# Transformer block with weight folding, LoRA attention and gated expert layer

A Trainium2 kernel in raw Bass, and a series of changes to it. Each change is traced through the code, then its result is given.

Four stages run in turn on the same five engine programs: a fold of the QKV weights, attention over 16 units of 128 tokens, a fold of the feed-forward weights, and the feed-forward pass with its routing. Operands are split into a high part, written by a scalar-engine copy to `F32R`, and a low part, the remainder that the vector engine or GpSimd subtracts; a product is then, in most places, the sum of three matmul passes in PSUM. In attention the units are pipelined on the tensor engine: while unit `u` is projected, the `BESIDE` table issues scores for unit `u - 1` and values for unit `u - 2`. All order between engines comes from explicit semaphores, with counts attached to the producing instruction and waits such as `wait_ge(pt_low, 2 * v + b + 1)`.

## The inputs

The reference program's inputs, by name, type and shape:

~~~text
x: float32 [32, 64, 1024]
itok_B_0_2: int32 [32]
itok_B_0_7: int32 [32]
L0_cond_W: float32 [1024, 1024]
L0_cond_lora_A: float32 [5, 1024, 32]
L0_cond_lora_B_w: float32 [1024, 32]
L0_attn_w_qkv: float32 [1536, 1024]
L0_attn_b_qkv: float32 [1536]
L0_attn_w_o: float32 [1024, 1024]
L0_attn_b_o: float32 [1024]
L0_cond2_W: float32 [1024, 1024]
L0_cond2_Wr: float32 [8, 1024]
L0_cond2_A: float32 [8, 16, 1024]
L0_cond2_B: float32 [8, 1024, 16]
L0_ffn_W_base: float32 [1024, 1024]
L0_ffn_b_base: float32 [1024]
L0_ffn_W_router: float32 [8, 1024]
L0_ffn_A: float32 [8, 16, 1024]
L0_ffn_B: float32 [8, 1024, 16]
~~~

## The kernel

This version passes the check below. Parts that the changes do not touch are left out, as marked.

~~~python
import numpy as np
import concourse.bass as bass
from concourse import mybir
from collections import namedtuple
from contextlib import ExitStack
F32 = mybir.dt.float32
F32R = mybir.dt.float32r
BF16 = mybir.dt.bfloat16
I32 = mybir.dt.int32
ALU = mybir.AluOpType
ACT = mybir.ActivationFunctionType
AX = mybir.AxisListType
P = 128
BATCH, SEQ, D = 32, 64, 1024
TOK = BATCH * SEQ
UNITS = TOK // P
BPU = P // SEQ
KT = D // P
HEADS, KVH, HD = 32, 8, 32
GRP = HEADS // KVH
QUADS = KVH // 4
QKV = (HEADS + 2 * KVH) * HD
QK = (HEADS + KVH) * HD
BANK = 512
NCH = QKV // BANK
LAB, LR = 5, 32
EXP, ER = 8, 16
ERS = EXP * ER
GATED = EXP + ERS
FOUT = D + GATED
FCOLS = FOUT + GATED
FCH = 256
SCALE = float(HD) ** -0.5
LORA_SCALE = 0.5
MOE_SCALE = 2.0
LANG_BIAS = 5.0
HALF = KT // 2
def need(engine, semaphore, value):
    if isinstance(value, int) and value <= 0:
        return
    engine.wait_ge(semaphore, value)
Programs = namedtuple("Programs", "sync scalar gpsimd vector tensor")
def build(nc, a):
    with ExitStack() as ctx:
        names = {}
        def sem(name):
            if name not in names:
                names[name] = ctx.enter_context(nc.semaphore(name))
            return names[name]
        a = dict(a, attn=nc.dram_tensor("attn_scratch", (UNITS, P, KT * P), F32, kind="Internal").ap())
        psum = ctx.enter_context(nc.psum_tensor("psum", [P, 8, BANK], F32))
        with ExitStack() as shared:
            _, lb1_h = (shared.enter_context(nc.sbuf_tensor(n, shape, dt)) for n, shape, dt in (
                ("slots_0_1", [P, 2, D], F32), ("lb_h", [P, KT, P], F32R)))
        ring = ctx.enter_context(nc.sbuf_tensor("ring", [P, 4, D], F32))
        with ExitStack() as shared:
            _, x1, x1_out, a_raw, index = (shared.enter_context(nc.sbuf_tensor(n, shape, dt)) for n, shape, dt in (
                ("x_place", [P, 2, D], F32), ("x1", [P, D], F32), ("x1_out", [P, D], F32),
                ("a_raw", [P, BPU, KT, LR], F32), ("index", [1, BATCH], I32)))
        with ExitStack() as shared:
            _, wo_raw = (shared.enter_context(nc.sbuf_tensor(n, shape, F32)) for n, shape in (
                ("c_h_place", [P, 4, D]), ("wo_raw", [P, 2, D])))
        c = ctx.enter_context(nc.sbuf_tensor("c_high_low", [P, 2, 2, KT, FCH], F32R))
# ... lines 64 to 74 left out
            def _(sp):
                for stage in (folding1, attend, folding2, forward):
                    stage.sync(sp)
            @block.scalar
            def _(act):
                for stage in (folding1, attend, folding2, forward):
                    stage.scalar(act)
            @block.gpsimd
            def _(pool):
                for stage in (folding1, attend, folding2, forward):
                    stage.gpsimd(pool)
            @block.vector
            def _(dve):
                for stage in (folding1, attend, folding2, forward):
                    stage.vector(dve)
            @block.tensor
            def _(pe):
                for stage in (folding1, attend, folding2, forward):
                    stage.tensor(pe)
def halves(c, b):
    flat = c[:, b, :, :].rearrange("p k c -> p (k c)")
    return flat[:, 0:D], flat[:, D:2 * D]
def by_tile(flat):
    return flat.rearrange("p (k t) -> p k t", k=KT)
class Fold:
    TILES = KT + 1
    GROUP = 3
    SETS = ((0, 1, 2), (5, 6, 7))
    FIRST = 4
    def __init__(self, sem, tag, psum, ring, c, odd, w_dram, c_dram, lb_dram, last_width,
                 w_raw, w_h, w_l, lb_h, lb_l, out_h, out_l, lora_h, lora_l, sums=None):
        self.psum, self.ring, self.c, self.c_h, self.c_l, self.odd = psum, ring, c, c[:, 0, :, :, :], c[:, 1, :, :, :], odd
        self.w_dram, self.c_dram, self.lb_dram, self.last_width = w_dram, c_dram, lb_dram, last_width
        self.w_raw, self.w_h, self.w_l, self.lb_h, self.lb_l = w_raw, w_h, w_l, lb_h, lb_l
        self.out_h, self.out_l, self.lora_h, self.lora_l = out_h, out_l, lora_h, lora_l
        self.chunks = c_dram.shape[0]
        self.sums = sums
        if sums is not None:
            self.copied, self.summed = sem(f"{tag}_copied"), sem(f"{tag}_summed")
        self.lr = lb_dram.shape[2]
        self.narrow = 4 * self.lr == P
        self.high_cols = 3 * self.lr if self.narrow else P
        self.lb_raw = ring[:, 3, 0:KT * self.lr].rearrange("p (k r) -> p k r", k=KT)
        self.lb_loaded, self.lb_high, self.lb_low = sem(f"{tag}_lb_loaded"), sem(f"{tag}_lb_high"), sem(f"{tag}_lb_low")
        self.w_loaded = [sem(f"{tag}_w_loaded{k}") for k in range(KT)]
        self.w_high, self.w_low = sem(f"{tag}_w_high"), sem(f"{tag}_w_low")
        self.chunk_loaded = [sem(f"{tag}_chunk_loaded{h}") for h in range(2)]
        self.chunk_high, self.chunk_low = sem(f"{tag}_chunk_high"), sem(f"{tag}_chunk_low")
        self.done = sem(f"{tag}_tile_done")
        self.w_free = sem(f"{tag}_w_free")
        self.out_high, self.out_low = sem(f"{tag}_out_high"), sem(f"{tag}_out_low")
    def later_chunks(self, engine, step):
        pairs = (self.chunks - 2) // 2
        if pairs > 1:
            with engine.Fori(0, pairs) as j:
                step(j, 1, FCH, False)
                step(j + 1, 0, FCH, False)
        for ch in range(2 * pairs + 1 if pairs > 1 else 1, self.chunks):
            last = ch == self.chunks - 1
            step(ch // 2, ch % 2, self.last_width if last else FCH, last)
    def buffer(self, e):
        return (e + self.odd) % 2
    def half(self, h):
        return slice(h * HALF, (h + 1) * HALF)
    def raw_chunk(self, h):
        return self.ring[:, h, :].rearrange("p (k c) -> p k c", k=HALF)
    def first_ps(self, i):
        return self.psum[:, i % self.FIRST, i // self.FIRST * FCH:(i // self.FIRST + 1) * FCH] if i < KT else self.psum[:, self.FIRST, 0:FCH]
    def tile(self, e, i, width, last):
        return self.sums[:, i % self.GROUP, 0:width] if last and self.sums is not None else self.tile_ps(e, i, width)
    def tile_ps(self, e, i, width):
        return self.psum[:, self.SETS[(e + i // self.GROUP) % 2][i % self.GROUP], 0:width]
    def load_chunk(self, sp, ch, h):
        sp.dma_start(self.raw_chunk(h), self.c_dram[bass.ds(ch, 1), :, self.half(h), :].rearrange("o p k c -> (o p) k c")).then_inc(self.chunk_loaded[h], 16)
    def load_next_chunk(self, sp, ch):
        for h in range(2):
            sp.wait_ge(self.chunk_low, 2 * ch - 1 + h)
            self.load_chunk(sp, ch, h)
    def load_w(self, sp, k):
        sp.dma_start(self.w_raw[k], self.w_dram[:, k, :]).then_inc(self.w_loaded[k], 16)
    def load_lora(self, sp):
        sp.dma_start(self.lb_raw, self.lb_dram).then_inc(self.lb_loaded, 16)
    def high_half(self, act, ch, e, h):
        act.wait_ge(self.chunk_loaded[h], 16 * (ch + 1))
        act.activation(self.c_h[:, self.buffer(e), self.half(h), :], self.raw_chunk(h), ACT.Copy).then_inc(self.chunk_high, 1)
    def high_chunk(self, act, ch, e):
        for h in range(2):
            self.high_half(act, ch, e, h)
    def high_w(self, act, k):
        act.wait_ge(self.w_loaded[k], 16)
        act.activation(self.w_h[:, k, :], self.w_raw[k], ACT.Copy).then_inc(self.w_high, 1)
    def high_lora(self, act):
        act.wait_ge(self.lb_loaded, 16)
        act.wait_ge(self.w_low, KT)
        for r in range(0, self.high_cols, self.lr):
            last = act.activation(self.lb_h[:, :, r:r + self.lr], self.lb_raw, ACT.Copy)
        last.then_inc(self.lb_high, 1)
    def high_out(self, act, i, j, e, width, src):
        dst = self.out_h(i, j, e, width) if i < KT else self.lora_h(j, e, width)
        act.activation(dst, src, ACT.Copy).then_inc(self.out_high, 1)
    def copy_side(self, act, ch, e, i, width):
        act.wait_ge(self.done, ch * self.TILES + i + 1)
        if i >= self.GROUP:
            act.wait_ge(self.out_low, ch * self.TILES + i + 1 - self.GROUP)
        act.activation(self.sums[:, i % self.GROUP, 0:width], self.tile_ps(e, i, 2 * width)[:, width:2 * width], ACT.Copy).then_inc(self.copied, 1)
    def high_first(self, act):
        for i in range(self.TILES):
            act.wait_ge(self.done, i + 1 + (self.FIRST if i < self.FIRST else 0))
            if self.FIRST <= i < KT:
                act.wait_ge(self.out_low, i - self.FIRST + 1)
            self.high_out(act, i, 0, 0, FCH, self.first_ps(i))
    def high_later(self, act, beside_last, before_end=None):
        def step(j, e, width, last):
            ch = 2 * j + e
            for i in range(self.TILES):
                if last and before_end and i == self.TILES - self.GROUP:
                    before_end()
                if last and self.sums is not None:
                    if i % self.GROUP == 0:
                        for n in range(i, i + self.GROUP):
                            self.copy_side(act, ch, e, n, width)
                    act.wait_ge(self.summed, i + 1)
                else:
                    act.wait_ge(self.done, ch * self.TILES + i + 1)
                self.high_out(act, i, j, e, width, self.tile(e, i, width, last))
                if i == 0:
                    if last:
                        beside_last(act)
                    else:
                        self.high_chunk(act, ch + 1, 1 - e)
        self.later_chunks(act, step)
    def low_half(self, dve, ch, e, h):
        dve.wait_ge(self.chunk_high, 2 * ch + h + 1)
        high = self.c_h[:, self.buffer(e), self.half(h), :]
        dve.tensor_tensor(self.c_l[:, self.buffer(e), self.half(h), :], self.raw_chunk(h), high.bitcast(F32), ALU.subtract).then_inc(self.chunk_low, 1)
    def low_chunk(self, dve, ch, e):
        for h in range(2):
            self.low_half(dve, ch, e, h)
    def low_lora(self, dve):
        dve.wait_ge(self.lb_high, 1)
# ... lines 215 to 221 left out
        dve.tensor_tensor(low, self.lb_raw, high, ALU.subtract).then_inc(self.lb_low, 1)
    def low_out(self, dve, i, j, e, width, src):
        pairs = [(self.out_l(i, j, e, width), self.out_h(i, j, e, width), src)] if i < KT else self.lora_l(j, e, width, src)
        for lo, hi, part in pairs:
            last = dve.tensor_tensor(lo, part, hi.bitcast(F32), ALU.subtract)
        last.then_inc(self.out_low, 1)
    def low_first(self, dve):
        for i in range(self.TILES):
            dve.wait_ge(self.out_high, i + 1)
            self.low_out(dve, i, 0, 0, FCH, self.first_ps(i))
    def low_later(self, dve, before_end=None):
        def step(j, e, width, last):
            ch = 2 * j + e
            for i in range(self.TILES):
                if last and before_end and i == self.TILES - self.GROUP:
                    before_end()
                if last and self.sums is not None and i % self.GROUP == 0:
                    for n in range(i, i + self.GROUP):
                        self.add_up(dve, e, n, width)
                dve.wait_ge(self.out_high, ch * self.TILES + i + 1)
                self.low_out(dve, i, j, e, width, self.tile(e, i, width, last))
                if i == 0 and not last:
                    self.low_chunk(dve, ch + 1, 1 - e)
        self.later_chunks(dve, step)
    def add_up(self, dve, e, i, width):
        dve.wait_ge(self.copied, i + 1)
        total = self.sums[:, i % self.GROUP, 0:width]
        dve.tensor_tensor(total, self.tile_ps(e, i, width), total, ALU.add).then_inc(self.summed, 1)
    def low_w(self, dve, k):
        dve.wait_ge(self.w_high, k + 1)
        dve.tensor_tensor(self.w_l[:, k, :], self.w_raw[k], self.w_h[:, k, :].bitcast(F32), ALU.subtract).then_inc(self.w_low, 1)
    def products(self, pe, out, i, k, e, width, start, only=None, beside=False):
        cols = slice(i * P, (i + 1) * P)
        sh, sl = (self.w_h[:, k, cols], self.w_l[:, k, cols]) if i < KT else (self.lb_h[:, k, :], self.lb_l[:, k, :])
        ch, cl = (c[:, self.buffer(e), k, 0:width] for c in (self.c_h, self.c_l))
        if beside:
            both = self.c[:, :, self.buffer(e), k, 0:width]
            passes = ((sh, both, out), (sl, ch, out[:, 0:width]))
        elif i == KT and self.narrow:
            passes = ((sh, ch, out), (sl, cl, out))
        else:
            passes = ((sh, ch, out), (sh, cl, out), (sl, ch, out))
        for n in range(len(passes)) if only is None else (only,):
            stationary, moving, to = passes[n]
            mm = pe.matmul(to, stationary, moving, start=start and n == 0, stop=k == KT - 1 and n == len(passes) - 1, skip_group_check=True)
        if k == KT - 1 and n == len(passes) - 1:
            mm.then_inc(self.done, 1)
        return mm
    def first(self, pe, k):
# ... lines 271 to 279 left out
    def first_lora(self, pe):
        pe.wait_ge(self.lb_low, 1)
        for k in range(KT):
            self.products(pe, self.first_ps(KT), KT, k, 0, FCH, k == 0)
    def later(self, pe):
        def step(j, e, width, last):
            ch = 2 * j + e
            for g in range(0, self.TILES, self.GROUP):
                for k in range(KT):
                    if g == 0 and k % HALF == 0:
                        pe.wait_ge(self.chunk_low, 2 * ch + k // HALF + 1)
                    for i in range(g, g + self.GROUP):
                        if k == 0 and not (isinstance(ch, int) and ch == 1 and g == 0):
                            pe.wait_ge(self.out_low, ch * self.TILES + i + 1 - 2 * self.GROUP)
                        beside = last and self.sums is not None
                        mm = self.products(pe, self.tile_ps(e, i, 2 * width if beside else width), i, k, e, width, k == 0, beside=beside)
                    if last and g + self.GROUP == self.TILES and k < KT - 1:
                        mm.then_inc(self.w_free, 1)
        self.later_chunks(pe, step)
def fold_qkv(nc, a, sem, keep, psum, ring, c, lb_h):
    def sb(name, shape, dt=F32R, stack=keep):
        return stack.enter_context(nc.sbuf_tensor(name, shape, dt))
    with nc.sbuf_tensor("w_raw", [P, KT, D], F32) as raw:
# ... lines 303 to 310 left out
    def part(p1, end):
        def columns(i, j, e, w):
            if isinstance(j, int) and 2 * j + e == chunks - 1:
                return end[:, i, 0:w]
            return p1[:, bass.ds(2 * j + e, 1), i, :].rearrange("p o c -> p (o c)")
        return columns
    def up(j, e, w):
        return pb[:, bass.ds((2 * j + e) * FCH, w)]
    def low_rows(j, e, w, src):
        r = slice(LR, 2 * LR)
        out = up(j, e, w)[r]
        return [(out, out, src[r])]
# ... lines 323 to 326 left out
def folding_qkv(fold, begin_next):
    def sync(sp):
# ... lines 329 to 332 left out
        fold.load_lora(sp)
        def step(j, e, width, last):
            fold.load_next_chunk(sp, 2 * j + e)
        fold.later_chunks(sp, step)
# ... lines 337 to 345 left out
    def gpsimd(pool):
        pass
# ... lines 348 to 356 left out
    def tensor(pe):
        for k in range(KT):
            fold.first(pe, k)
        fold.first_lora(pe)
        fold.later(pe)
    return Programs(sync, scalar, gpsimd, vector, tensor)
def load_unit(sp, sem, a, ring, u, half):
    cols = slice(half * HALF * P, (half + 1) * HALF * P)
    sp.dma_start(ring[:, 3, cols], a["x_t"][bass.ds(u, 1), :, half * HALF:(half + 1) * HALF, :]
                 .rearrange("o p k t -> (o p) (k t)")).then_inc(sem(f"x_in{half}"), 16)
def attention(nc, a, sem, keep, psum, ring, c_h, c_l, a_raw, index, fold1, fold2):
    def sb(name, shape, dt=F32):
        return keep.enter_context(nc.sbuf_tensor(name, shape, dt))
# ... lines 370 to 377 left out
    NH = HEADS + KVH
# ... lines 379 to 418 left out
    def k_tiles():
        return keys[:, :].rearrange("p (n t) -> p n t", t=SEQ)
    def q_ps(turn, at, n):
        return t_ps[:, turn, at * P:(at + n) * P].rearrange("p (n b t) -> p n b t", n=n, b=BPU)
    def diag(vb, b, h):
        flat = vb[h * SEQ:(h + 1) * SEQ, b, :, :, :, :].rearrange("p q j c d -> p q (j c d)")
        return flat.rearrange("p q (m d) -> p q m d", d=HD)[:, :, h:h + 7:6, :]
    TURNS = [(0, ["k0", "k1", 0, 1]), (1, [2, 3, 4, 5]), (0, [6, 7])]
# ... lines 427 to 434 left out
    def ks(half):
        return slice(half * HALF, (half + 1) * HALF)
    def sync(sp):
        def load_x(u):
            for half in range(2):
                need(sp, x_low, 2 * u + half - 1)
                load_unit(sp, sem, a, ring, u, half)
        def load_a(u):
            need(sp, a_low, u)
            for b in range(BPU):
                lab = sp.value_load(index[0:1, bass.ds(u * BPU + b, 1)], min_val=0, max_val=LAB - 1)
                sp.dma_start(a_raw[:, b, :, :], a["lora_a"][bass.ds(lab, 1), :, :, :].rearrange("o p k r -> (o p) k r")).then_inc(a_in, 16)
# ... lines 447 to 469 left out
        for half in range(2):
            load_unit(sp, sem, a, ring, 0, half)
        sp.wait_ge(fold1.done, fold1.TILES * (fold1.chunks - 1))
        sp.dma_start(index[:, :], a["labeler"]).then_inc(index_in, 16)
        sp.wait_ge(index_in, 16)
        load_a(0)
        sp.wait_ge(fold1.done, fold1.TILES * fold1.chunks)
        for dst, src in consts:
            sp.dma_start(dst, src).then_inc(const_in, 16)
# ... lines 479 to 482 left out
    def high_x(act, u, half):
        act.wait_ge(x_in[half], 16 * (u + 1))
        need(act, half_done, 2 * u + half - 1)
        act.activation(x_h[:, ks(half), :], x_raw[:, ks(half), :], ACT.Copy).then_inc(x_high, 1)
    def high_a(act, u):
        act.wait_ge(a_in, 32 * (u + 1))
        need(act, low_done, u)
        act.activation(a_h[:, :, :].rearrange("p k (b r) -> p b k r", b=BPU), a_raw[:, :, :, :], ACT.Copy).then_inc(a_high, 1)
    def begin(act):
        high_x(act, 0, 0)
        high_a(act, 0)
        high_x(act, 0, 1)
    def scalar(act):
        def queries(v, turn, at, n0, n1):
            return act.activation(q_h[:, :, n0:n1, :].rearrange("p b n t -> p n b t"), q_ps(turn, at, n1 - n0), ACT.Copy)
        def values_out(w, b):
            act.wait_ge(pv_done, 2 * w + b + 1)
            if b == 0:
                need(act, stored, 16 * w)
            act.activation(attn[:, :, b, :], s_ps[:, b, :].rearrange("p (k t) -> p k t", k=KT), ACT.Copy).then_inc(pv_out, 1)
        def probs_high(w, b):
            act.wait_ge(pt_done, 2 * w + b + 1)
            act.activation(pt_h[:, :, :, :, :].rearrange("p q j g t -> p q (j g t)"), t_ps[:, :, :], ACT.Copy).then_inc(pt_high, 1)
        def exp_scores(v, b, sums):
            act.wait_ge(s_sub, 2 * v + b + 1)
            if sums:
# ... lines 509 to 514 left out
        def step(u, main, score, value, nxt):
# ... lines 516 to 518 left out
            if score:
                act.wait_ge(qkv_out, v + 1)
                act.activation(v_hl[:, 0, :, :, :, :].rearrange("p q j h d -> p (q j h d)"), qkv[:, QK:QKV], ACT.Copy).then_inc(v_high, 1)
            if value:
                if score and not main:
# ... lines 524 to 535 left out
            if score:
                act.wait_ge(qk_t, 3 * v + 1)
                need(act, k_low, v)
                act.activation(keys[:, :], t_ps[:, 0, 0:QUADS * P], ACT.Copy).then_inc(k_out, 1)
                queries(v, 0, 2, 0, 2).then_inc(qk_high, 1)
                act.wait_ge(qk_t, 3 * v + 2)
                queries(v, 1, 0, 2, 6).then_inc(qk_high, 1)
                act.wait_ge(k_out, v + 1)
                for c in range(4):
                    act.activation(k_h[:, :, :, c, :].rearrange("p q b t -> p (q b) t"), k_tiles(), ACT.Copy, scale=hmask[:, c:c + 1]).then_inc(k_high, 1)
                act.wait_ge(qk_t, 3 * v + 3)
                queries(v, 0, 0, 6, 8).then_inc(qk_high, 1)
# ... lines 548 to 566 left out
            if main:
# ... lines 568 to 572 left out
                act.wait_ge(low_t, u + 1)
                act.activation(lows[:, :], low_ps, ACT.Copy).then_inc(low_high, 1)
            if nxt:
                high_a(act, u + 1)
# ... lines 577 to 581 left out
        act.activation(mask_r[:, :], mask_f[:, 0:BANK], ACT.Copy)
        act.activation(mask_l[:, :], mask_f[:, BANK:BANK + P], ACT.Copy).then_inc(mask_ready, 1)
        fold2.high_chunk(act, 0, 0)
        steps(act, step)
    def gpsimd(pool):
        def split_x(u, half):
            pool.wait_ge(x_high, 2 * u + half + 1)
            pool.tensor_tensor(x_l[:, ks(half), :], x_raw[:, ks(half), :], x_h[:, ks(half), :].bitcast(F32), ALU.subtract).then_inc(x_low, 1)
        def split_a(u):
            pool.wait_ge(a_high, u + 1)
            pool.tensor_tensor(a_l[:, :, :].rearrange("p k (b r) -> p b k r", b=BPU), a_raw[:, :, :, :],
                               a_h[:, :, :].bitcast(F32).rearrange("p k (b r) -> p b k r", b=BPU), ALU.subtract).then_inc(a_low, 1)
        def normalise(v, b):
            pool.wait_ge(s_inv, 2 * v + b + 1)
            rows = prob[:, b, :, :, :].rearrange("p g c k -> p (g c) k")
            pool.tensor_tensor(rows, rows, sinv[:, b, :, :].rearrange("p g c -> p (g c)").unsqueeze(2).to_broadcast([P, 2 * KVH, SEQ]),
                               ALU.mult).then_inc(s_norm, 1)
# ... lines 599 to 616 left out
        split_x(0, 1)
        pool.wait_ge(fold1.done, fold1.TILES * fold1.chunks)
        pool.memset(vb_h[:, :, :, :, :, :].bitcast(F32), 0.0).then_inc(vb_zero, 1)
        pool.memset(vb_l[:, :, :, :, :, :].bitcast(F32), 0.0).then_inc(vb_zero, 1)
        steps(pool, step)
    def vector(dve):
        def rotate(v, part):
            pairs = qkv[:, 0:QK].rearrange("p (h i two) -> p h i two", i=HD // 2, two=2)
            for n, (dst, table) in enumerate(((roped[:, :, :, part], (cos, sin)[part]), (rot_t[:, part, :, :], (sin, cos)[part]))):
                last = dve.tensor_tensor(dst, pairs[:, :, :, n], table[:, :].unsqueeze(1).to_broadcast([P, NH, HD // 2]), ALU.mult)
            last.then_inc((rot_re, rot_im)[part], 1)
        def probs_low(w, b):
            dve.wait_ge(pt_high, 2 * w + b + 1)
            dve.tensor_tensor(pt_l[:, :, :, :, :].rearrange("p q j g t -> p q (j g t)"), t_ps[:, :, :],
                              pt_h[:, :, :, :, :].bitcast(F32).rearrange("p q j g t -> p q (j g t)"), ALU.subtract).then_inc(pt_low, 1)
        def queries(v, turn, at, n0, n1):
            dve.tensor_tensor(q_l[:, :, n0:n1, :].rearrange("p b n t -> p n b t"), q_ps(turn, at, n1 - n0),
                              q_h[:, :, n0:n1, :].bitcast(F32).rearrange("p b n t -> p n b t"), ALU.subtract).then_inc(qk_low, 1)
        def flat(b):
            return prob[:, b, :, :, :].rearrange("p g c k -> p (g c) k")
        def row(t, b):
            return t[:, b, :, :].rearrange("p g c -> p (g c)")
        def inverse_sum(v, b, summed=False):
            dve.wait_ge(s_exp, 2 * v + b + 1)
            if not summed:
# ... lines 642 to 644 left out
        def step(u, main, score, value, nxt):
# ... lines 646 to 673 left out
            if score:
# ... lines 675 to 700 left out
                less_max(0)
                if main:
                    less_max(1)
                    inverse_sum(v, 0, True)
                else:
                    fold2.low_w(dve, 5)
                    inverse_sum(v, 0)
                    fold2.low_w(dve, 6)
                    less_max(1)
            if score and main:
                inverse_sum(v, 1)
            if main:
                dve.wait_ge(low_high, u + 1)
                rows = slice(2 * LR, 3 * LR)
                dve.tensor_tensor(lows[rows, :], low_ps[rows, :], lows[rows, :].bitcast(F32), ALU.subtract).then_inc(low_ready, 1)
                dve.wait_ge(qkv_done, u + 1)
                need(dve, v_high, u)
                need(dve, v_low, u)
                need(dve, rot_im, u)
                dve.wait_ge(const_in, 16 * len(consts))
                for n in range(NCH):
                    to, bias = (t[:, n * BANK:(n + 1) * BANK].rearrange("p (o c) -> p o c", o=2) for t in (qkv, b_bc))
                    dve.tensor_tensor(to, out[n] if n < NCH - 1 else psum[:, 2:4, 0:FCH], bias, ALU.add).then_inc(bank_out if n < NCH - 1 else qkv_out, 1)
        fold2.low_chunk(dve, 0, 0)
        steps(dve, step)
    def tensor(pe):
        PASSES = ((x_h, w_h), (x_h, w_l), (x_l, w_h))
        def moving(w, n, k):
            chunks, end = w
            return chunks[:, 2 * n:2 * n + 2, k, :] if n < 2 else chunks[:, 4, k, :] if n == 2 else end[:, k, :]
        def parts(k):
            every = range(len(PASSES))
            if k == 0:
                return [[(n, p) for n in pieces for p in every] for pieces in ((0,), (1,), (2, 3))]
            if k < KT - 1:
                return [[(n, p) for n in range(4)] for p in every]
            rest = [[(n, p) for n in range(3)] for p in every]
            return [[(3, p) for p in every] + rest[0]] + rest[1:]
        def project(u, k, part):
# ... lines 740 to 743 left out
            if isinstance(u, int) and u == 0 and part == 0:
                pe.wait_ge(fold1.out_low, (fold1.chunks - 1) * fold1.TILES + max(k + 1, 2 * fold1.GROUP))
            for n, p in parts(k)[part]:
                first = k == 0 and p == 0
# ... lines 748 to 754 left out
                if k == KT - 1 and n == 3 and p == len(PASSES) - 1:
                    mm.then_inc(low_done, 1)
            if k == KT - 1 and part == 0:
                transpose_down(u)
            if k % HALF == HALF - 1 and part == len(PASSES) - 1:
                mm.then_inc(half_done, 1)
        def transpose_qk(v, turns):
            if 0 in turns:
# ... lines 763 to 765 left out
            for turn in turns:
# ... lines 767 to 769 left out
                for at, n in enumerate(tiles):
                    col = (QUADS * GRP + int(n[1]) if isinstance(n, str) else n) * P
                    mm = pe.transpose(t_ps[:, to, at * P:(at + 1) * P], flat[:, col:col + P], ident[:, :])
                mm.then_inc(qk_t, 1)
        def scores(v, b):
            if b == 0:
# ... lines 776 to 780 left out
            for g in range(2):
                pe.matmul(s_ps[:, g, :], mask_l[:, :], mask_r[:, :], start=True, stop=False)
                for q in range(QUADS):
                    o = s_ps[:, g, q * 4 * SEQ:(q + 1) * 4 * SEQ]
                    cols = slice(q * GRP + 2 * g, q * GRP + 2 * g + 2)
                    for n, (qq, kk) in enumerate(((q_h, k_h), (q_h, k_l), (q_l, k_h))):
                        mm = pe.matmul(o, qq[:, b, cols, :].rearrange("p g t -> p (g t)"), kk[:, q, b, :, :].rearrange("p c t -> p (c t)"),
                                       start=False, stop=q == QUADS - 1 and n == 2)
            mm.then_inc(s_done, 1)
        def transpose_p(v, b):
            pe.wait_ge(s_norm, 2 * v + b + 1)
            if b == 1:
                pe.wait_ge(pt_low, 2 * v + 1)
            for q in range(QUADS):
                for j in range(2):
                    for g in range(2):
                        at = (j * 2 + g) * P
                        c = q * 4 + j * 2
                        mm = pe.transpose(t_ps[:, q, at:at + P], prob[:, b, g, c:c + 2, :].rearrange("p c k -> p (c k)"), ident[:, :])
            mm.then_inc(pt_done, 1)
        def attend(v, b):
            pe.wait_ge(pt_low, 2 * v + b + 1)
            if b == 0:
                pe.wait_ge(vb_high, v + 1)
                pe.wait_ge(vb_low, v + 1)
                pe.wait_ge(s_sub, 2 * v + 2)
            n = 0
            for q in range(QUADS):
                for j in range(2):
                    for vv, pp in ((vb_h, pt_h), (vb_h, pt_l), (vb_l, pt_h)):
                        mm = pe.matmul(s_ps[:, b, q * 4 * SEQ:(q + 1) * 4 * SEQ], vv[:, b, q, j, :, :].rearrange("p c d -> p (c d)"),
                                       pp[:, q, j, :, :].rearrange("p g t -> p (g t)"), start=n % 6 == 0, stop=n % 6 == 5)
                        n += 1
            mm.then_inc(pv_done, 1)
        def transpose_down(u):
            if isinstance(u, int) and u == 0:
                pe.wait_ge(const_in, 16 * len(consts))
                pe.wait_ge(mask_ready, 1)
                pe.wait_ge(fold1.out_low, fold1.chunks * fold1.TILES)
            pe.wait_ge(low_copied, u + 1)
            pe.transpose(low_ps, low4[:, :, :].rearrange("p n r -> p (n r)"), ident[:, :]).then_inc(low_t, 1)
        def up(u):
            pe.wait_ge(low_ready, u + 1)
            for n in range(4):
                cols = pb[:, n * BANK:(n + 1) * BANK].rearrange("p (o c) -> p o c", o=2) if n < 2 else pb[:, (n + 2) * FCH:(n + 3) * FCH]
                mm = pe.matmul(out[n], lows[:, :], cols, start=False, stop=True, skip_group_check=True)
            mm.then_inc(qkv_done, 1)
        BESIDE = {(0, 0): [(transpose_p, 2, 0)], (1, 0): [(attend, 2, 0), (transpose_p, 2, 1)],
                  (2, 1): [(attend, 2, 1), (transpose_qk, 1, (0, 1))], (3, 1): [(transpose_qk, 1, (2,))],
                  (4, 0): [(scores, 1, 0)], (5, 1): [(scores, 1, 1)]}
        def last_values():
            v = UNITS - 1
            transpose_p(v, 0)
            fold2.first(pe, KT - 2)
            attend(v, 0)
            fold2.first(pe, KT - 1)
            transpose_p(v, 1)
            pe.wait_ge(pv_out, 2 * v + 1)
            fold2.first_lora(pe)
            attend(v, 1)
        def step(u, main, score, value, nxt):
            if not main and not score:
                last_values()
                return
            for k in range(KT):
                for part in range(3):
# ... lines 847 to 849 left out
                    if main:
                        project(u, k, part)
                if not main and k < KT - 2:
                    if k == 0:
                        pe.wait_ge(qkv_out, UNITS)
                    fold2.first(pe, k)
            if main:
                up(u)
        steps(pe, step)
        pe.wait_ge(pv_out, 2 * UNITS)
    return Programs(sync, scalar, gpsimd, vector, tensor), begin
def fold_ffn(nc, a, sem, keep, psum, ring, c, wo_raw):
    def sb(name, shape, dt=F32R):
        return keep.enter_context(nc.sbuf_tensor(name, shape, dt))
    early = [wo_raw[:, 1, :], ring[:, 0, :], ring[:, 1, :]]
    with nc.sbuf_tensor("w2_raw", [P, KT - len(early), D], F32) as raw:
        w_raw = early + [raw[:, k, :] for k in range(KT - len(early))]
    g_h, g_l = sb("g_h", [P, FOUT]), sb("g_l", [P, FOUT])
    lb_h, lb_l = sb("lb2_h", [P, KT, P]), sb("lb2_l", [P, KT, P])
    spare = sb("spare", [P, (KT - 1) * D - 2 * FOUT - 2 * KT * P], F32)
    sums, spare = spare[:, 0:Fold.GROUP * GATED].rearrange("p (n c) -> p n c", c=GATED), spare[:, Fold.GROUP * GATED:]
    w_h, w_l = sb("w2_h", [P, KT, D]), sb("w2_l", [P, KT, D])
    fr_h, fr_l = sb("fr_h", [P, KT, FCOLS]), sb("fr_l", [P, KT, FCOLS])
    def part(fr):
        return lambda i, j, e, w: fr[:, i, bass.ds((2 * j + e) * FCH, w)] if w == FCH else fr[:, i, FOUT:FCOLS]
    def up(g):
        return lambda j, e, w: g[:, bass.ds((2 * j + e) * FCH, w)]
    fold = Fold(sem, "f2", psum, ring, c, 1, a["w_2"], a["last_t"], a["b2_up"], GATED,
                w_raw, w_h, w_l, lb_h, lb_l, part(fr_h), part(fr_l), up(g_h),
                lambda j, e, w, src: [(up(g_l)(j, e, w), up(g_h)(j, e, w), src)], sums)
    fold.fr_h, fold.fr_l, fold.g_h, fold.g_l, fold.spare, fold.early = fr_h, fr_l, g_h, g_l, spare, len(early)
    return fold
def folding_ffn(fold, begin_next, first_weights):
    def sync(sp):
        def step(j, e, width, last):
            if j > 0:
                fold.load_next_chunk(sp, 2 * j + e)
        fold.later_chunks(sp, step)
    def scalar(act):
        fold.high_first(act)
        fold.high_later(act, begin_next, lambda: first_weights[0](act))
    def gpsimd(pool):
        pass
    def vector(dve):
        fold.low_first(dve)
        fold.low_later(dve, lambda: first_weights[1](dve))
    def tensor(pe):
        fold.later(pe)
    return Programs(sync, scalar, gpsimd, vector, tensor)
WEIGHTS = KT + 3
def weight_slot(n):
    return (n % 4, n // 4 + 1) if n < KT else (2 + n % 2, KT // 4 + 1 + (n - KT) // 2)
# ... lines 902 to 910 left out
def load_attn(sp, sem, a, ring, u, half):
    cols = slice(half * HALF * P, (half + 1) * HALF * P)
    sp.dma_start(ring[:, 3, cols], a["attn"][bass.ds(u, 1), :, cols].rearrange("o p c -> (o p) c")).then_inc(sem(f"at_in{half}"), 16)
def load_tokens(sp, sem, a, ring, u):
    sp.dma_start(ring[:, 2, :], a["x_tok"][bass.ds(u, 1), :, :].rearrange("o p d -> (o p) d")).then_inc(sem("xt_in"), 16)
def feed_forward(nc, a, sem, keep, psum, ring, c_h, c_l, wo_raw, x1, x1_out, fold2):
    def sb(name, shape, dt=F32):
        return keep.enter_context(nc.sbuf_tensor(name, shape, dt))
# ... lines 919 to 958 left out
    FIRST = 4
    ROUTE_STEPS = 13
# ... lines 961 to 971 left out
    def ks(half):
        return slice(half * HALF, (half + 1) * HALF)
    def sync(sp):
# ... lines 975 to 981 left out
        for n in range(WEIGHTS):
            at, times = weight_slot(n)
            if n < 2:
                sp.wait_ge(fold2.done, fold2.TILES * (fold2.chunks - 1))
            elif n < 4:
                sp.wait_ge(fold2.chunk_low, 2 * fold2.chunks - 3 + n)
# ... lines 988 to 1004 left out
    def high_attn(act, u, half):
        act.wait_ge(at_in[half], 16 * (u + 1))
        need(act, wo_done, 2 * u)
        act.activation(at_h[:, ks(half), :], at_raw[:, ks(half), :], ACT.Copy).then_inc(at_high, 1)
    def high_weight(act, n):
        at, times = weight_slot(n)
        act.wait_ge(w_in[at], 16 * times)
        act.activation(weights[n][0], weight_piece(ring, wo_raw, a, n)[0], ACT.Copy).then_inc(w_high, 1)
    def low_weight(dve, n):
        dve.wait_ge(w_high, n + 1)
        dve.tensor_tensor(weights[n][1], weight_piece(ring, wo_raw, a, n)[0], weights[n][0].bitcast(F32), ALU.subtract).then_inc(w_low, 1)
    def high_first(act):
        for n in range(FIRST):
            act.wait_ge(fold2.w_free, n + 1)
            high_weight(act, n)
    def low_first(dve):
        for n in range(FIRST):
            low_weight(dve, n)
    def begin(act):
        for half in range(2):
            high_attn(act, 0, half)
    def scalar(act):
        def gated(v, r):
            act.wait_ge(route_step, (v * 2 + r) * ROUTE_STEPS + 3)
            act.activation(ex[:, :], ex[:, :], ACT.Exp).then_inc(route_exp, 1)
            act.wait_ge(z_t, 2 * v + r + 1)
            act.activation(zt_h[:, :], z_ps[:, 0:P], ACT.Copy).then_inc(z_high, 1)
        def step(u, main, gating, nxt):
            v = u - 1
# ... lines 1034 to 1036 left out
            if main:
                for half in range(2):
                    act.wait_ge(x1_t, 2 * u + half + 1)
                    act.activation(x1t_h[:, ks(half), :].rearrange("p k t -> p (k t)"), x_ps[:, half, :], ACT.Copy).then_inc(x1_high, 1)
                    if not gating:
                        high_weight(act, KT + half)
# ... lines 1043 to 1051 left out
        def split_attn(u, half):
            pool.wait_ge(at_high, 2 * u + half + 1)
            pool.tensor_tensor(at_l[:, ks(half), :], at_raw[:, ks(half), :], at_h[:, ks(half), :].bitcast(F32), ALU.subtract).then_inc(at_low, 1)
        def bias_x(u):
            pool.wait_ge(x_in, 16 * (u + 1))
            pool.tensor_tensor(x_raw, x_raw, bo_bc[:, :], ALU.add).then_inc(x_bias, 1)
# ... lines 1058 to 1071 left out
    def vector(dve):
# ... lines 1073 to 1077 left out
        dve.wait_ge(lang_step, 2)
        dve.tensor_scalar(lang_bias[:, :, :], lang_bias[:, :, :], LANG_BIAS, None, ALU.mult).then_inc(lang_step, 1)
        dve.wait_ge(lang_step, 3)
        for n in range(FIRST, KT):
# ... lines 1082 to 1085 left out
            def link(instruction):
                count[0] += 1
                instruction.then_inc(route_step, 1)
                dve.wait_ge(route_step, steps_before + count[0])
# ... lines 1090 to 1124 left out
        def split_x1(u, half):
            dve.wait_ge(x1_high, 2 * u + half + 1)
            dve.tensor_tensor(x1t_l[:, ks(half), :].rearrange("p k t -> p (k t)"), x_ps[:, half, :],
                              x1t_h[:, ks(half), :].rearrange("p k t -> p (k t)").bitcast(F32), ALU.subtract).then_inc(x1_low, 1)
# ... lines 1129 to 1153 left out
    def tensor(pe):
        def project(u, n, k):
# ... lines 1156 to 1164 left out
            if k == KT - 1:
                mm.then_inc(wo_done, 1)
        def transpose_z(v, r):
            pe.wait_ge(route_step, (v * 2 + r + 1) * ROUTE_STEPS)
            need(pe, z_low, 2 * v + r)
            pe.transpose(z_ps[:, 0:P], z[:, :, :].rearrange("p e r -> p (e r)"), ident[:, :]).then_inc(z_t, 1)
        def second_up(v):
            pe.wait_ge(z_low, 2 * v + 1)
            for n in (2, 0, 1):
# ... lines 1174 to 1177 left out
                if n == 2:
                    mm.then_inc(up_done, 1)
        def last_up(v):
            pe.wait_ge(z_low, 2 * v + 2)
            for n in range(2):
                for s, w in ((zt_h, bf_h), (zt_h, bf_l), (zt_l, bf_h)):
                    mm = pe.matmul(b_ps[:, n, :], s[:, :], w[:, n * BANK:(n + 1) * BANK], start=False, stop=s is zt_l)
                mm.then_inc(base_done, 1)
        def transpose_x1(u, half):
            pe.wait_ge(x1_ready, 2 * u + half + 1)
            need(pe, x1_low, 2 * u - 1 + half)
            for k in range(half * HALF, (half + 1) * HALF):
                at = (k % HALF) * P
                mm = pe.transpose(x_ps[:, half, at:at + P], x1[:, k * P:(k + 1) * P], ident[:, :])
            mm.then_inc(x1_t, 1)
        def forward(u):
            need(pe, route_step, 2 * u * ROUTE_STEPS)
# ... lines 1195 to 1203 left out
            for half in range(2):
# ... lines 1205 to 1209 left out
                if half == 1:
                    mm.then_inc(f_done, 1)
                for n in range(2):
                    for k in range(half * HALF, (half + 1) * HALF):
                        piece(n, k)
        def step(u, main, gating, nxt):
# ... lines 1216 to 1235 left out
            if main:
                transpose_x1(u, 1)
                if isinstance(u, int) and u == 0:
                    pe.wait_ge(fold2.out_low, fold2.chunks * fold2.TILES)
                forward(u)
        pe.wait_ge(consts_in, 16 * len(consts))
        steps(pe, step)
    return Programs(sync, scalar, gpsimd, vector, tensor), begin, (high_first, low_first)
def kernel(**inputs):
# ... lines 1245 to 1248 left out
    tensors = {n: nc.dram_tensor(f"in_{n}", v.shape, mybir.dt.from_np(v.dtype), kind="ExternalInput").ap() for n, v in arrays.items()}
    tensors["out"] = nc.dram_tensor("out", (UNITS, P, D), F32, kind="ExternalOutput").ap()
# ... lines 1251 to 1254 left out
    def by_k(w):
        return w.reshape(KT, P, -1).transpose(1, 0, 2)
    def heads_first(w):
        w = w.reshape(QUADS, 4, GRP, HD, -1)
        return w.transpose(0, 2, 1, 3, 4).reshape(HEADS * HD, -1)
# ... lines 1260 to 1304 left out
~~~

## The check

Each version is built for the chip and then run in the instruction-level simulator with its race detector on. The run must end, and the outputs must be finite and agree with the reference within bounds. A version can fail by a data race (a PSUM bank conflict among them), a semaphore race, a deadlock, NaN or inf, wrong values, a read of memory that it has not written, or a refusal by the build. The simulator fills memory that was never written with NaN and refuses most reads of bytes that still belong to an earlier tile.

## Change 1, to the kernel above

~~~diff
--- before.py
+++ after.py
@@ -713,12 +713,12 @@
                 dve.wait_ge(low_high, u + 1)
                 rows = slice(2 * LR, 3 * LR)
                 dve.tensor_tensor(lows[rows, :], low_ps[rows, :], lows[rows, :].bitcast(F32), ALU.subtract).then_inc(low_ready, 1)
-                dve.wait_ge(qkv_done, u + 1)
                 need(dve, v_high, u)
                 need(dve, v_low, u)
                 need(dve, rot_im, u)
                 dve.wait_ge(const_in, 16 * len(consts))
                 for n in range(NCH):
+                    dve.wait_ge(qkv_done, NCH * u + n + 1)
                     to, bias = (t[:, n * BANK:(n + 1) * BANK].rearrange("p (o c) -> p o c", o=2) for t in (qkv, b_bc))
                     dve.tensor_tensor(to, out[n] if n < NCH - 1 else psum[:, 2:4, 0:FCH], bias, ALU.add).then_inc(bank_out if n < NCH - 1 else qkv_out, 1)
         fold2.low_chunk(dve, 0, 0)
@@ -799,7 +799,7 @@
                         mm = pe.transpose(t_ps[:, q, at:at + P], prob[:, b, g, c:c + 2, :].rearrange("p c k -> p (c k)"), ident[:, :])
             mm.then_inc(pt_done, 1)
         def attend(v, b):
-            pe.wait_ge(pt_low, 2 * v + b + 1)
+            pe.wait_ge(pt_high, 2 * v + b + 1)
             if b == 0:
                 pe.wait_ge(vb_high, v + 1)
                 pe.wait_ge(vb_low, v + 1)
@@ -824,7 +824,8 @@
             for n in range(4):
                 cols = pb[:, n * BANK:(n + 1) * BANK].rearrange("p (o c) -> p o c", o=2) if n < 2 else pb[:, (n + 2) * FCH:(n + 3) * FCH]
                 mm = pe.matmul(out[n], lows[:, :], cols, start=False, stop=True, skip_group_check=True)
-            mm.then_inc(qkv_done, 1)
+                if n != 2:
+                    mm.then_inc(qkv_done, 1)
         BESIDE = {(0, 0): [(transpose_p, 2, 0)], (1, 0): [(attend, 2, 0), (transpose_p, 2, 1)],
                   (2, 1): [(attend, 2, 1), (transpose_qk, 1, (0, 1))], (3, 1): [(transpose_qk, 1, (2,))],
                   (4, 0): [(scores, 1, 0)], (5, 1): [(scores, 1, 1)]}
~~~

The change counts `qkv_done` once per bank, moves the vector engine's wait on it into the bank loop, and makes `attend` wait for `pt_high` instead of `pt_low`. Two things are to be checked: whether each `qkv_done` count awaited covers every `up` matmul into the bank then read, and whether `pt_l` is written by `probs_low` before `attend` multiplies by it.

`NCH` is 1536 // 512 = 3, and `up` issues four matmuls per unit. `if n != 2` leaves increments after n = 0, 1 and 3, three per unit, which matches `NCH * u + n + 1`. The reads of `out[0]` and `out[1]` each follow their own product. The third read, `psum[:, 2:4, 0:FCH]`, needs the 256-column products n = 2 and n = 3. By the Trainium skill's page "TensorE: Matmul & The Clock Gate", matmuls complete in program order, so the third count covers both. This place holds.

`probs_high` raises `pt_high` once `pt_h` is written. Two engines wait for that one count: `probs_low`, which then writes `pt_l`, and now `attend`. The other waits, on `vb_high`, `vb_low` and `s_sub`, count no write of `pt_l`, and the `pt_low` wait in `transpose_p(v, 1)` stands behind `attend(v, 0)`.

In `attend(0, 0)` the product `(vb_h, pt_l)` comes second, after one 256-column matmul, while the vector engine still has 1024 columns of `t_ps` to subtract. The tensor engine reads `pt_l` before its first write, from bytes that do not yet hold it.

Verdict: it reads memory that it has not written, or goes out of bounds.

Result: the version read memory that it had not written, or went out of bounds.

~~~text
RuntimeError: Attempt to read data for sbuf tensor pt_l (id: 67) accessed memory that's potentially conflicting with
  - w_l (line 301, 
~~~

## Change 2, to the kernel above

~~~diff
--- before.py
+++ after.py
@@ -713,12 +713,12 @@
                 dve.wait_ge(low_high, u + 1)
                 rows = slice(2 * LR, 3 * LR)
                 dve.tensor_tensor(lows[rows, :], low_ps[rows, :], lows[rows, :].bitcast(F32), ALU.subtract).then_inc(low_ready, 1)
-                dve.wait_ge(qkv_done, u + 1)
                 need(dve, v_high, u)
                 need(dve, v_low, u)
                 need(dve, rot_im, u)
                 dve.wait_ge(const_in, 16 * len(consts))
                 for n in range(NCH):
+                    dve.wait_ge(qkv_done, NCH * u + n + 1)
                     to, bias = (t[:, n * BANK:(n + 1) * BANK].rearrange("p (o c) -> p o c", o=2) for t in (qkv, b_bc))
                     dve.tensor_tensor(to, out[n] if n < NCH - 1 else psum[:, 2:4, 0:FCH], bias, ALU.add).then_inc(bank_out if n < NCH - 1 else qkv_out, 1)
         fold2.low_chunk(dve, 0, 0)
@@ -799,17 +799,19 @@
                         mm = pe.transpose(t_ps[:, q, at:at + P], prob[:, b, g, c:c + 2, :].rearrange("p c k -> p (c k)"), ident[:, :])
             mm.then_inc(pt_done, 1)
         def attend(v, b):
-            pe.wait_ge(pt_low, 2 * v + b + 1)
+            pe.wait_ge(pt_high, 2 * v + b + 1)
             if b == 0:
                 pe.wait_ge(vb_high, v + 1)
                 pe.wait_ge(vb_low, v + 1)
                 pe.wait_ge(s_sub, 2 * v + 2)
             n = 0
-            for q in range(QUADS):
-                for j in range(2):
-                    for vv, pp in ((vb_h, pt_h), (vb_h, pt_l), (vb_l, pt_h)):
+            for vv, pp in ((vb_h, pt_h), (vb_l, pt_h), (vb_h, pt_l)):
+                if pp is pt_l:
+                    pe.wait_ge(pt_low, 2 * v + b + 1)
+                for q in range(QUADS):
+                    for j in range(2):
                         mm = pe.matmul(s_ps[:, b, q * 4 * SEQ:(q + 1) * 4 * SEQ], vv[:, b, q, j, :, :].rearrange("p c d -> p (c d)"),
-                                       pp[:, q, j, :, :].rearrange("p g t -> p (g t)"), start=n % 6 == 0, stop=n % 6 == 5)
+                                       pp[:, q, j, :, :].rearrange("p g t -> p (g t)"), start=n == 0, stop=pp is pt_l and j == 1, skip_group_check=True)
                         n += 1
             mm.then_inc(pv_done, 1)
         def transpose_down(u):
@@ -824,7 +826,8 @@
             for n in range(4):
                 cols = pb[:, n * BANK:(n + 1) * BANK].rearrange("p (o c) -> p o c", o=2) if n < 2 else pb[:, (n + 2) * FCH:(n + 3) * FCH]
                 mm = pe.matmul(out[n], lows[:, :], cols, start=False, stop=True, skip_group_check=True)
-            mm.then_inc(qkv_done, 1)
+                if n != 2:
+                    mm.then_inc(qkv_done, 1)
         BESIDE = {(0, 0): [(transpose_p, 2, 0)], (1, 0): [(attend, 2, 0), (transpose_p, 2, 1)],
                   (2, 1): [(attend, 2, 1), (transpose_qk, 1, (0, 1))], (3, 1): [(transpose_qk, 1, (2,))],
                   (4, 0): [(scores, 1, 0)], (5, 1): [(scores, 1, 1)]}
~~~

The change makes `attend` run its products pass by pass with one `start` per bank and a later `pt_low` wait, and counts `qkv_done` per bank. Two things are to be checked: whether each column range of `s_ps[:, b]` begins by overwriting and then keeps all its products, and whether each `qkv_done` count awaited covers the `up` matmuls into the bank read.

`s_ps[:, b, :]` is 512 fp32 columns, one bank, and `vv` has 4 * 32 = 128 columns, so every product writes all four quadrants. The first matmul alone has `start`. By the Trainium skill's page "PSUM — Partial Sum Buffer" it clears the bank's written bits and overwrites its own columns, 0:256. Then q = 0, j = 1 adds; q = 1, j = 0 finds 256:512 clear and overwrites; j = 1 adds. The other two passes add, which gives six products per range, with no further `start` between. `pt_high` covers `pt_h`, and the `pt_low` wait precedes the first `pt_l` product.

`up` now increments after n = 0, 1 and 3: three per unit, equal to `NCH`. Counts 1 and 2 follow the products into `out[0]` and `out[1]`. Count 3 follows n = 3, and n = 2 has finished too, since matmuls complete in program order (the Trainium skill, "TensorE: Matmul & The Clock Gate"). The products n = 0 and n = 1 are 512 columns wide and fill whole banks, so a read of one meets no later `up` matmul there. Both places hold.

Verdict: it passes the check.

Result: the version passed the check.

## Change 3, on top of change 2

~~~diff
--- before.py
+++ after.py
@@ -799,7 +799,7 @@
                         mm = pe.transpose(t_ps[:, q, at:at + P], prob[:, b, g, c:c + 2, :].rearrange("p c k -> p (c k)"), ident[:, :])
             mm.then_inc(pt_done, 1)
         def attend(v, b):
-            pe.wait_ge(pt_high, 2 * v + b + 1)
+            pe.wait_ge(pt_low, 2 * v + b + 1)
             if b == 0:
                 pe.wait_ge(vb_high, v + 1)
                 pe.wait_ge(vb_low, v + 1)
~~~

The change makes `attend` wait for `pt_low` rather than `pt_high` before its first matmul, keeping the later `pt_low` wait before the `pt_l` pass. Two things are to be checked: whether reaching that `pt_low` count guarantees that `pt_h` is fully written, and whether `probs_low` can reach it without work the tensor engine issues only after this wait.

`probs_low(w, b)` opens with `dve.wait_ge(pt_high, 2 * w + b + 1)`, and its one subtraction raises `pt_low` by 1 on completion. `pt_high` is raised by the activation that writes all of `pt_h`. So `pt_low` at 2 * v + b + 1 is reached only after `pt_high` has reached the same count, and the new wait implies the one it replaces. The next `probs_high` needs a `pt_done` from the next `transpose_p`, which stands behind this `attend` in the tensor engine's program, so `pt_h` is not overwritten early. The first place holds.

In the version it starts from, the tensor engine already waits for this same count before the `pt_l` pass. Between the two points it issues eight matmuls, `(vb_h, pt_h)` and `(vb_l, pt_h)` over two q and two j. None carries an increment; only the last of the twelve raises `pv_done`. No engine can therefore be waiting for those eight. `transpose_p(v, b)`, which feeds `pt_done`, then `pt_high`, then `pt_low`, precedes `attend(v, b)` in `BESIDE` and in `last_values`. No circle closes, and the later wait finds its count already reached.

Verdict: it passes the check.

Result: the version passed the check.
